# A change to a kernel

A Trainium2 kernel in Tile. Each change is traced through the code before it is run; then its result is given, and at the end why.

## The inputs

From the reference program:

~~~python
kernel_name = 'mk_sandwich_d2_jaxref_r8_d8c273'
~~~

The reference program's inputs, by name, type and shape:

~~~text
L0_attn_x: float32 [4, 1024, 128]
L0_attn_time_decay: float32 [128]
L0_attn_time_first: float32 [128]
L0_attn_time_shift: float32 [1, 1, 128]
L0_attn_Wk: float32 [128, 128]
L0_attn_Wv: float32 [128, 128]
L0_attn_Wr: float32 [128, 128]
L0_attn_Wck: float32 [512, 128]
L0_attn_Wcv: float32 [128, 512]
L0_attn_Wcr: float32 [128, 128]
L0_attn_ln1_w: float32 [128]
L0_attn_ln1_b: float32 [128]
L0_attn_ln2_w: float32 [128]
L0_attn_ln2_b: float32 [128]
L0_ffn_w_gate: float32 [16, 128]
L0_ffn_w1_e: float32 [16, 64, 128]
L0_ffn_w3_e: float32 [16, 64, 128]
L0_ffn_w2_e: float32 [16, 128, 64]
L0_ffn_w1_s: float32 [128, 128]
L0_ffn_w3_s: float32 [128, 128]
L0_ffn_w2_s: float32 [128, 128]
L1_attn_Wq: float32 [128, 128]
L1_attn_Wk: float32 [128, 128]
L1_attn_Wv: float32 [128, 128]
L1_attn_Wbeta: float32 [128, 32]
L1_attn_bbeta: float32 [32]
L1_attn_Wo: float32 [128, 128]
L1_attn_bo: float32 [128]
L1_attn_ln_gamma: float32 [128]
L1_attn_ln_beta: float32 [128]
L1_ffn_attn_norm_w: float32 [128]
L1_ffn_ffn_norm_w: float32 [128]
L1_ffn_wq: float32 [128, 128]
L1_ffn_wk: float32 [32, 128]
L1_ffn_wv: float32 [32, 128]
L1_ffn_wo: float32 [128, 128]
L1_ffn_gate_w: float32 [8, 128]
L1_ffn_expert_w: float32 [8, 128, 128]
~~~

## The kernel

This version passes the check below. Parts that the changes do not touch are left out, as marked.

~~~python
from contextlib import ExitStack
import numpy as np
import concourse.bass as bass
import concourse.tile as tile
from concourse import mybir
from concourse.masks import make_causal_mask, make_identity
from concourse._compat import with_exitstack
FP = mybir.dt.float32
BF = mybir.dt.bfloat16
AF = mybir.ActivationFunctionType
ALU = mybir.AluOpType
AX = mybir.AxisListType
PSUM = bass.MemoryType.PSUM
P = 128
NB = 4
T = 1024
CH = 512
NH = T // CH
NBLK = T // P
MASKED = -1.0e30
VECS = [
    "time_first", "time_shift", "ln1_w", "ln1_b", "ln2_w", "ln2_b", "bo", "ln_gamma",
    "ln_beta", "attn_norm_w", "ffn_norm_w", "bbeta0", "bbeta1",
]
VI = {n: i for i, n in enumerate(VECS)}
def r3(ap, a):
    return ap.rearrange("p (a b) -> p a b", a=a)
@with_exitstack
def sandwich(ctx: ExitStack, tc: tile.TileContext, x, vecs, cmats, rope, selb, wa, wb, wc, wd, out):
    nc = tc.nc
    const = ctx.enter_context(tc.tile_pool(name="const", bufs=1))
    pc = ctx.enter_context(tc.tile_pool(name="pc", bufs=2))
    for_ab = ExitStack()
    pb = for_ab.enter_context(tc.tile_pool(name="pb", bufs=1))
    pa = for_ab.enter_context(tc.tile_pool(name="pa", bufs=2))
    nc.scalar.preload_act_table_set("natural_log_exp_and_others")
    cm = const.tile([P, 4, P], FP, name="cm")
    nc.sync.dma_start(out=cm, in_=cmats.rearrange("p (a b) -> p a b", a=4))
    center, mean, blockones, selden = (cm[:, i, :] for i in range(4))
    vt = const.tile([P, len(VECS)], FP, name="vt")
    nc.sync.dma_start(out=vt, in_=vecs)
    def vec(name):
        i = VI[name]
        return vt[:, i : i + 1]
    xT = [const.tile([P, T], FP, name=f"xT{b}") for b in range(NB)]
    xtok = {}
    def load_x(b, h):
        xt = pa.tile([P, 4, P], FP, tag="xtok", name="xtok")
        nc.sync.dma_start(out=xt, in_=x[b, h * CH : (h + 1) * CH, :].rearrange("(n p) c -> p n c", p=P))
        xtok[b, h] = xt
    load_x(0, 0)
    wat = pa.tile([P, 12, P], FP, name="wat", bufs=1)
    nc.sync.dma_start(out=wat, in_=wa.rearrange("p (a b) -> p a b", a=12))
    load_x(0, 1)
    wbt = pb.tile([P, 3 * 1024 + 3 * 128 + 16], FP, name="wbt")
    nc.sync.dma_start(out=wbt, in_=wb)
    selt = pb.tile([16, 8, P], FP, name="selt")
    nc.sync.dma_start(out=selt, in_=selb.rearrange("e (c p) -> e c p", c=8))
    wct = pc.tile([P, 4 * P + 32], FP, name="wct", bufs=1)
    nc.sync.dma_start(out=wct, in_=wc)
    ident = const.tile([P, P], FP, name="ident")
    make_identity(nc, ident)
    def filled(val, name):
        t = const.tile([P, 1], FP, name=name)
        nc.gpsimd.memset(t, val)
        return t
    one = filled(1.0, "one")
    eps5 = filled(1e-5, "eps5")
    eps6 = filled(1e-6, "eps6")
    class Room:
        def __init__(self, pool, stage, bufs, sbuf=None):
            self.pool, self.stage, self.bufs, self.sbuf = pool, stage, bufs, sbuf
        def __call__(self, shape, name, dt=FP):
            return self.pool.tile(shape, dt, tag="mm" + self.stage, name=name, bufs=self.bufs)
        def scratch(self, tag, shape=(P, CH), bufs=2):
            return self.sbuf.tile(list(shape), FP, tag=tag, name=tag, bufs=bufs)
    def chunk(h):
        return slice(h * CH, (h + 1) * CH)
    def rstd(pp, var, eps, n=CH, tag="rs"):
        r = pp.scratch(tag, (P, n))
        nc.scalar.activation(r, var, AF.Ln, bias=eps)
        nc.scalar.activation(r, r, AF.Exp, scale=-0.5)
        return r
    def layernorm(pp, src, dst, w=None, bias=None, add_to=None):
        pc_ = pp([P, CH], "ln_c")
        nc.tensor.matmul(pc_, lhsT=center, rhs=src, start=True, stop=True)
        sq = pp.scratch("sq", bufs=1)
        nc.scalar.activation(sq, pc_, AF.Square)
        pv = pp([P, CH], "ln_v")
        nc.tensor.matmul(pv, lhsT=mean, rhs=sq, start=True, stop=True)
        rs = rstd(pp, pv, eps5)
        if add_to is not None:
            nc.vector.tensor_mul(rs, pc_, rs)
            nc.gpsimd.tensor_add(dst, add_to, rs)
        elif w is None:
            nc.vector.tensor_mul(dst, pc_, rs)
        else:
            nc.vector.scalar_tensor_tensor(rs, pc_, w, rs, op0=ALU.mult, op1=ALU.mult)
            nc.vector.tensor_scalar_add(dst, rs, bias)
    def rmsnorm(pp, src, dst, w):
        sq = pp.scratch("sq", bufs=1)
        nc.scalar.activation(sq, src, AF.Square)
        pv = pp([P, CH], "rms_v")
        nc.tensor.matmul(pv, lhsT=mean, rhs=sq, start=True, stop=True)
        rs = rstd(pp, pv, eps6)
        nc.vector.scalar_tensor_tensor(dst, src, w, rs, op0=ALU.mult, op1=ALU.mult)
    def sigmoid(dst, src, plus=0.0):
        nc.vector.tensor_scalar(dst, src, plus, -41.0, ALU.add, ALU.max)
        nc.scalar.activation(dst, dst, AF.Exp, scale=-1.0)
        nc.scalar.activation(dst, dst, AF.Ln, bias=one)
        nc.scalar.activation(dst, dst, AF.Exp, scale=-1.0)
    def project(pp, lhsT, rhs, name):
        ps = pp([P, CH], name)
        nc.tensor.matmul(ps, lhsT=lhsT, rhs=rhs, start=True, stop=True)
        return ps
    def topk(vals, nb, n_e, k, restart, pool):
        v8 = pool.tile([P, nb, 8], FP, name="v8")
        for n in range(nb):
            nc.vector.max(out=v8[:, n, :], in_=vals[:, n, :])
        shape = [P, nb, n_e]
        thr = v8[:, :, k - 1 : k].to_broadcast(shape)
        sel = pool.tile(shape, FP, name="sel")
        nc.vector.tensor_tensor(sel, vals, thr, op=ALU.is_gt)
        eq = pool.tile(shape, FP, name="eq")
        nc.vector.tensor_tensor(eq, vals, thr, op=ALU.is_equal)
        left = pool.tile([P, nb, 1], FP, name="left")
        nc.vector.tensor_reduce(left, sel, AX.X, ALU.add)
        nc.vector.tensor_scalar(left, left, -1.0, float(k), ALU.mult, ALU.add)
        nth = pool.tile(shape, FP, name="nth")
# ... lines 130 to 134 left out
        nc.vector.tensor_tensor(nth, nth, left.to_broadcast(shape), op=ALU.is_le)
# ... lines 136 to 138 left out
    def restarts(nb, n_e, pool, name):
        t = pool.tile([P, nb, n_e], FP, name=name, bufs=1)
        nc.gpsimd.memset(t, 1.0)
        nc.gpsimd.memset(t[:, :, 0:1], 0.0)
        return t
    def normalized(w, nb, n_e, plus, pool):
        s = pool.tile([P, nb, 1], FP, name="wsum")
        nc.vector.tensor_reduce(s, w, AX.X, ALU.add)
        if plus:
            nc.vector.tensor_scalar_add(s, s, plus)
        nc.vector.reciprocal(s, s)
        nc.vector.tensor_mul(w, w, s.to_broadcast([P, nb, n_e]))
    nfirst = const.tile([P, 1], FP, name="nfirst")
    nc.gpsimd.tensor_scalar_mul(nfirst, vec("time_first"), -1.0)
    def stage_a(b, pp):
        ts = vec("time_shift")
        x1 = pa.tile([P, T], FP, tag="x1", name="x1")
        h2 = pa.tile([P, T + 1], FP, tag="h2", name="h2", bufs=1)
        carry = pa.tile([P, 4], FP, tag="carry", name="carry")
# ... lines 158 to 161 left out
        def chained(tag, which, bufs=1):
            t = pa.tile([P, CH + 1], FP, tag=tag, name=tag, bufs=bufs)
            nc.gpsimd.tensor_copy(t[:, 0:1], carry[:, which : which + 1])
            return t
        def keep(t, which, h):
            if h + 1 < NH:
                nc.gpsimd.tensor_copy(carry[:, which : which + 1], t[:, CH : CH + 1])
        for h in range(NH):
# ... lines 170 to 180 left out
            xxx = pa.tile([P, CH], FP, tag="xxx", name="xxx")
            nc.gpsimd.tensor_sub(xxx, hs[:, 1:], hs[:, :CH])
            nc.vector.scalar_tensor_tensor(xxx, xxx, ts, hs[:, 1:], op0=ALU.mult, op1=ALU.add)
            k = pa.tile([P, CH], FP, tag="k", name="k")
            v = pa.tile([P, CH], FP, tag="v", name="v")
            r = pa.tile([P, CH], FP, tag="r", name="r", bufs=1)
# ... lines 187 to 192 left out
            d = pa.tile([P, CH], FP, tag="d", name="d", bufs=1)
# ... lines 194 to 221 left out
        for h in range(NH):
            c = chunk(h)
            now = h2[:, 1 + h * CH : 1 + (h + 1) * CH]
            xx2 = pa.tile([P, CH], FP, tag="xxx", name="xx2")
# ... lines 226 to 228 left out
            for j in range(4):
                kc = pa.tile([P, CH], FP, tag="kc", name="kc", bufs=4)
# ... lines 231 to 233 left out
            rc = pa.tile([P, CH], FP, tag="rc", name="rc", bufs=1)
# ... lines 235 to 241 left out
    tri = pb.tile([P, 4, 4], FP, name="tri")
# ... lines 243 to 251 left out
    def stage_b(b, pp):
        n1 = pb.tile([P, T], FP, tag="n1", name="n1")
# ... lines 254 to 258 left out
        s = pb.tile([P, NBLK, 16], FP, name="s")
        nc.vector.tensor_scalar_max(s, pg, -87.0)
        nc.scalar.activation(s, s, AF.Exp, scale=-1.0)
# ... lines 262 to 264 left out
        hi = pb.tile([P, NBLK * 4, 2], FP, name="hi")
        lo = pb.tile([P, NBLK * 4, 2], FP, name="lo")
# ... lines 267 to 269 left out
        best = pb.tile([P, NBLK * 4], FP, name="best")
        nc.vector.tensor_max(best, hi[:, :, 0], hi[:, :, 1])
        second = pb.tile([P, NBLK * 4], FP, name="second")
        nc.vector.tensor_tensor(second, hi[:, :, 0], hi[:, :, 1], op=ALU.min)
        other = pb.tile([P, NBLK * 4], FP, name="other")
# ... lines 275 to 280 left out
        gt = pb.tile(shape, FP, name="gt")
        nc.vector.tensor_tensor(gt, theirs, mine, op=ALU.is_gt)
        ge = pb.tile(shape, FP, name="ge")
# ... lines 284 to 286 left out
        allowed = pb.tile([P, NBLK, 4], FP, name="allowed")
        nc.vector.tensor_reduce(allowed, gt, AX.X, ALU.add)
        nc.vector.tensor_single_scalar(allowed, allowed, 2.0, op=ALU.is_lt)
        masked = pb.tile([P, NBLK, 16], FP, name="masked")
# ... lines 291 to 293 left out
        sel = topk(masked, NBLK, 16, 4, restart16, pb)
        nc.vector.tensor_mul(sel, sel, s)
        normalized(sel, NBLK, 16, 1e-6, pb)
        comb = pb.tile([16, T], FP, tag="comb", name="comb")
# ... lines 298 to 302 left out
        for h in range(NH):
            c = chunk(h)
            hid = []
            for j in range(9):
# ... lines 307 to 309 left out
                g = pb.tile([P, CH], FP, tag="g", name="g", bufs=2)
                sigmoid(g, pgate)
                nc.vector.tensor_mul(g, pgate, g)
                a = pb.tile([P, CH], FP, tag="hid", name="hid", bufs=10)
# ... lines 314 to 321 left out
            y = pb.tile([P, CH], FP, tag="g", name="y", bufs=2)
# ... lines 323 to 327 left out
    wrot = pc.tile([P, 2, P], FP, name="wrot", bufs=1)
# ... lines 329 to 333 left out
    wvrep = pc.tile([P, 8, P], FP, name="wvrep", bufs=1)
# ... lines 335 to 339 left out
    wbrep = pc.tile([P, 2, P], FP, name="wbrep", bufs=1)
# ... lines 341 to 345 left out
    into = pc.tile([P, 8, P], FP, name="into", bufs=1)
# ... lines 347 to 353 left out
    def stage_c(b, pp):
        behind = pc.tile([P, 2, 9], FP, tag="behind", name="behind")
        for h in range(NH):
            c = chunk(h)
            n2 = pc.tile([P, CH], FP, tag="n2", name="n2")
            phi = [pc.tile([P, CH], FP, tag=f"phi{i}", name=f"phi{i}") for i in range(2)]
            beta = [pc.tile([P, CH], FP, tag=f"beta{i}", name=f"beta{i}", bufs=1) for i in range(2)]
            turn = pc.tile([P, 2, CH], FP, tag="turn", name="turn", bufs=1)
# ... lines 362 to 364 left out
            for i in range(2):
                straight = project(pp, wqk[i], n2, "qk_ps")
                turned = project(pp, wrot[:, i, :], n2, "rot_ps")
                u = pc.tile([P, CH], FP, tag="u", name="u", bufs=1)
                w = pc.tile([P, CH], FP, tag="w", name="w", bufs=1)
# ... lines 370 to 381 left out
            qz = pc.tile([P, CH], FP, tag="qz", name="qz", bufs=1)
            for e in [8, 0, 1, 2, 3, 4, 5, 6, 7]:
                if e == 8:
                    kv = k
                else:
                    kv = pc.tile([P, CH], FP, tag="kv", name="kv")
                    nc.vector.tensor_mul(kv, project(pp, wvrep[:, e, :], n2, "v_ps"), k)
                st = [pc.tile([P, CH], FP, tag=f"st{i}", name=f"st{i}") for i in range(2)]
                for i in range(2):
                    before = behind[:, i, e : e + 1]
                    nc.vector.tensor_tensor_scan(
                        st[i], beta[i], kv, before if h else 0.0, op0=ALU.mult, op1=ALU.add,
                    )
                    if h + 1 < NH:
                        nc.gpsimd.tensor_copy(before, st[i][:, CH - 1 : CH])
                qs = pc.tile([P, CH], FP, tag="qs", name="qs")
                nc.gpsimd.tensor_add(qs, st[0], st[1])
                nc.vector.tensor_mul(qs, qs, q)
                if e == 8:
                    pd = project(pp, blockones, qs, "den_ps")
                    nc.vector.tensor_scalar_add(qz, pd, 1e-6)
                    nc.vector.reciprocal(qz, qz)
                else:
                    nc.tensor.matmul(pn, lhsT=into[:, e, :], rhs=qs, start=(e == 0), stop=(e == 7))
                yield
            nc.vector.tensor_mul(qz, pn, qz)
            po = project(pp, wo_c, qz, "o_ps")
            hh = pc.tile([P, CH], FP, tag="u", name="hh", bufs=1)
            nc.vector.scalar_tensor_tensor(hh, po, vec("bo"), n2, op0=ALU.add, op1=ALU.add)
            ho = pc.tile([P, CH], FP, tag="w", name="ho", bufs=1)
            layernorm(pp, hh, ho, vec("ln_gamma"), vec("ln_beta"))
            yield
            layernorm(pp, ho, xT[b][:, c], add_to=xT[b][:, c])
            yield
    def whole(steps):
        for _ in steps:
            pass
    with tc.tile_pool(name="pp1", bufs=1, space=PSUM) as psum:
# ... lines 420 to 431 left out
    pd = ctx.enter_context(tc.tile_pool(name="pd", bufs=2))
    pk = ctx.enter_context(tc.tile_pool(name="pk", bufs=1))
    dram = ctx.enter_context(tc.tile_pool(name="dram", bufs=2, space=bass.MemoryType.DRAM))
    psum = ctx.enter_context(tc.tile_pool(name="pp2", bufs=2, space=PSUM))
    scores, pp, room_f = Room(psum, "s", 2), Room(psum, "d", 2), Room(psum, "c", 2, pc)
    wdt = pk.tile([P, 128 + 32 + 32 + 512 + 8 + 1024], FP, name="wdt")
    nc.sync.dma_start(out=wdt, in_=wd)
    identb = pk.tile([P, P], BF, name="identb")
    nc.gpsimd.tensor_copy(identb, ident)
    later = pk.tile([P, P], BF, name="later")
    laterT = pk.tile([P, 4, P], BF, name="laterT")
    m = pk.tile([P, P], FP, tag="m", name="m")
    make_causal_mask(nc, m, MASKED)
    nc.gpsimd.tensor_copy(later, m)
    mt = pk.tile([P, P], FP, tag="m", name="mt")
    nc.gpsimd.memset(mt, 0.0)
    nc.gpsimd.affine_select(
        out=mt, in_=mt, compare_op=ALU.is_ge, fill=MASKED, base=0,
        pattern=[[1, P]], channel_multiplier=-1,
    )
    for r in range(4):
        nc.gpsimd.tensor_copy(laterT[:, r, :], mt)
    wv_d, wo_d, wgate_d = wdt[:, 160:192], r3(wdt[:, 192:704], 4), wdt[:, 704:712]
    wexp = wdt[:, 712:]
    restart8 = restarts(4, 8, pk, "restart8")
    QSCALE = float(1.0 / np.sqrt(8).astype(np.float32))
    KROWS, ROWS = 72, 75
    keys_r = [pk.tile([P, 4, T], BF, name=f"keys_r{i}") for i in range(2)]
    for kr in keys_r:
        nc.gpsimd.memset(kr[64:128], -1.0)
    def parts3(dst, src, first):
        left = pd.tile(list(src.shape), FP, tag="left3", name="left3", bufs=1)
        nc.gpsimd.tensor_sub(left, src, first)
        nc.gpsimd.tensor_copy(dst[:, 1], left)
        nc.gpsimd.tensor_sub(dst[:, 2], left, dst[:, 1])
    n3s, qrs, vas, drams = {}, {}, {}, {}
    def heads(b, h):
        c = chunk(h)
        if h == 0:
            vas[b] = pd.tile([P, NBLK, 4, 32], FP, tag="va", name="va")
            nc.gpsimd.memset(vas[b], 0.0)
            nc.gpsimd.memset(vas[b][:, :, :, 8:9], 1.0)
            drams[b] = (
                dram.tile([3, P, T], BF, tag="dq", name="dq"), dram.tile([3, 32, T], BF, tag="dk", name="dk"),
            )
        dq, dk = drams[b]
        n3 = n3s[b, h] = pd.tile([P, CH], FP, tag="n3", name="n3", bufs=4)
        layernorm(room_f, xT[b][:, c], n3)
        a = pd.tile([P, CH], FP, tag="a", name="a", bufs=1)
        rmsnorm(room_f, n3, a, vec("attn_norm_w"))
        yield
        for w, n, scale, to, name in (
            (wdt[:, 128:160], 32, 1.0, dk, "k"), (wdt[:, 0:128], P, QSCALE, dq, "q"),
        ):
            ps = room_f([n, CH], name + "_ps")
            nc.tensor.matmul(ps, lhsT=w, rhs=a, start=True, stop=True)
            whole_ = pd.tile([n, CH], FP, tag="whole", name=name + "w", bufs=1)
            part = pd.tile([n, 3, CH], BF, tag="part", name=name + "p", bufs=1)
            nc.scalar.activation(part[:, 0], ps, AF.Copy, scale=scale)
            nc.scalar.activation(whole_, ps, AF.Copy, scale=scale)
            parts3(part, whole_, part[:, 0])
            nc.sync.dma_start(out=to.rearrange("i p t -> p i t")[:, :, c], in_=part)
            yield
        pv = room_f([P, 4, 32], "v_ps")
        for j in range(4):
            nc.tensor.matmul(pv[:, j, :], lhsT=a[:, j * P : (j + 1) * P], rhs=wv_d, start=True, stop=True)
        for j in range(4):
            nc.vector.tensor_copy(vas[b][:, h * 4 + j, :, 0:8], r3(pv[:, j, :], 4))
        yield
    def spread(b, h):
        c = chunk(h)
        dq, dk = drams[b]
        kr = keys_r[b % 2]
        qr = qrs[b, h] = pd.tile([P, 16, CH], BF, tag="qr", name="qr")
        for i in range(3):
            for j in range(3):
                rows = slice((3 * i + j) * 8, (3 * i + j + 1) * 8)
                nc.sync.dma_start(out=kr[rows, :, c], in_=dk[j].rearrange("(g d) t -> d g t", d=8)[:, :, c])
                nc.sync.dma_start(out=qr[rows, :, :], in_=dq[i].rearrange("(h d) t -> d h t", d=8)[:, :, c])
    def maxima(b, i):
        qr, kr = qrs[b, i // 4], keys_r[b % 2]
        tb = slice(i % 4 * P, (i % 4 + 1) * P)
        n_s = (i + 1) * P
        ms = pd.tile([P, 16], FP, tag="ms", name="ms", bufs=3)
        in_bank = min(8, CH // n_s) if n_s <= CH else 0
        def unit(h0):
            sc = scores([P, 2 * CH], "sc")
            if in_bank:
                n = min(2 * in_bank, 16)
                for k in range(n):
                    o = (k // in_bank) * CH + (k % in_bank) * n_s
                    h = h0 + k
                    nc.tensor.matmul(
                        sc[:, o : o + n_s], lhsT=qr[0:KROWS, h, tb], rhs=kr[0:KROWS, h // 4, 0:n_s],
                        start=(k % in_bank == 0), stop=False, skip_group_check=True,
                    )
                    nc.tensor.matmul(
                        sc[:, o + n_s - P : o + n_s], lhsT=identb, rhs=later, start=False, stop=True,
                        skip_group_check=True,
                    )
                view = r3(sc, 2)[:, :, : in_bank * n_s].rearrange("p a (k s) -> p a k s", s=n_s)
                nc.vector.tensor_reduce(r3(ms[:, h0 : h0 + n], 2), view, AX.X, ALU.max)
            else:
                for c0 in range(0, n_s, CH):
                    w = min(CH, n_s - c0)
                    last = c0 + w == n_s
                    nc.tensor.matmul(
                        sc[:, c0 : c0 + w], lhsT=qr[0:KROWS, h0, tb], rhs=kr[0:KROWS, h0 // 4, c0 : c0 + w],
                        start=True, stop=not last,
                    )
                    if last:
                        nc.tensor.matmul(sc[:, n_s - P : n_s], lhsT=identb, rhs=later, start=False, stop=True)
                nc.vector.tensor_reduce(ms[:, h0 : h0 + 1], sc[:, :n_s], AX.X, ALU.max)
        def rows():
            mp = pd.tile([P, 3, 16], BF, tag="mp", name="mp", bufs=3)
            left = pd.tile([P, 16], FP, tag="ml", name="ml", bufs=3)
            nc.vector.tensor_copy(mp[:, 0], ms)
            nc.vector.tensor_sub(left, ms, mp[:, 0])
            nc.vector.tensor_copy(mp[:, 1], left)
            nc.vector.tensor_sub(mp[:, 2], left, mp[:, 1])
            pm = pp([48, P], "m_ps", BF)
            nc.tensor.transpose(pm, mp.rearrange("p i h -> p (i h)"), identb)
            mt = pd.tile([48, P], BF, tag="mt", name="mt", bufs=3)
            nc.vector.tensor_copy(mt, pm)
            for k in range(3):
                nc.sync.dma_start(out=qr[KROWS + k : KROWS + k + 1, :, tb], in_=mt[16 * k : 16 * k + 16, :])
        return [lambda h0=h0: unit(h0) for h0 in range(0, 16, 2 * in_bank or 1)] + [rows]
    box = [None]
    def weighted(b, i):
        qr, kr, va = qrs[b, i // 4], keys_r[b % 2], vas[b]
        tb = slice(i % 4 * P, (i % 4 + 1) * P)
        pav = pp([P, CH], "av")
        held = []
        def product():
            j, gp, pr = held.pop(0)
            for gg in range(2):
                g = 2 * gp + gg
                nc.tensor.matmul(
                    pav[32 * g : 32 * g + 32, :], lhsT=va[:, j, g, :], rhs=pr[:, gg, :],
                    start=(j == 0), stop=(j == i),
                )
        def unit(j, gp):
            sc = scores([P, 2 * CH], "sc")
            for gg in range(2):
                g = 2 * gp + gg
                nc.tensor.matmul(
                    sc[:, gg * CH : (gg + 1) * CH], lhsT=kr[0:ROWS, g, j * P : (j + 1) * P],
                    rhs=qr[0:ROWS, 4 * g : 4 * g + 4, tb], start=True, stop=(j < i),
                )
            if j == i:
                for gg in range(2):
                    nc.tensor.matmul(
                        sc[:, gg * CH : (gg + 1) * CH], lhsT=identb, rhs=laterT.rearrange("p r t -> p (r t)"),
                        start=False, stop=True,
                    )
            pr = pd.tile([P, 2, CH], FP, tag="pr", name="pr", bufs=4)
            nc.scalar.activation(pr.rearrange("p a t -> p (a t)"), sc, AF.Exp)
            held.append((j, gp, pr))
            if len(held) > 2:
                product()
        def finish():
            while held:
                product()
            av = pd.tile([P, CH], FP, tag="avs", name="av_sb", bufs=1)
            nc.vector.tensor_copy(av, pav)
            pden = project(pp, selden, av, "den_ps")
            rden = pd.tile([P, CH], FP, tag="rden", name="rden", bufs=1)
            nc.scalar.activation(rden, pden, AF.Ln)
            nc.scalar.activation(rden, rden, AF.Exp, scale=-1.0)
            if i % 4 == 0:
                box[0] = pd.tile([P, 4, CH], FP, tag="oT", name="oT", bufs=1)
            oT = box[0]
            nc.vector.tensor_mul(oT[:, :, (i % 4) * P : (i % 4 + 1) * P], r3(av, 4), r3(rden, 4))
            if i % 4 == 3:
                n3 = n3s[b, i // 4]
                po = pp([P, CH], "wo_ps")
                for r in range(4):
                    nc.tensor.matmul(po, lhsT=wo_d[:, r, :], rhs=oT[:, r, :], start=(r == 0), stop=(r == 3))
                nc.vector.tensor_add(n3, po, n3)
        return [lambda j=j, gp=gp: unit(j, gp) for j in range(i + 1) for gp in range(2)] + [finish]
    def experts(b, h):
        hT = n3s[b, h]
        n4 = pd.tile([P, CH], FP, tag="n4", name="n4", bufs=1)
        rmsnorm(room_f, hT, n4, vec("ffn_norm_w"))
        pg = room_f([P, 4, 8], "gate_ps")
        for n in range(4):
            nc.tensor.matmul(pg[:, n, :], lhsT=n4[:, n * P : (n + 1) * P], rhs=wgate_d, start=True, stop=True)
        lg = pd.tile([P, 4, 8], FP, name="lg")
        nc.vector.tensor_copy(lg, pg)
        yield
        sel = topk(lg, 4, 8, 2, restart8, pd)
        top = pd.tile([P, 4, 1], FP, name="top")
        nc.vector.tensor_reduce(top, lg, AX.X, ALU.max)
        nc.vector.tensor_sub(lg, lg, top.to_broadcast([P, 4, 8]))
        nc.scalar.activation(lg, lg, AF.Exp)
        nc.vector.tensor_mul(sel, sel, lg)
        normalized(sel, 4, 8, 0.0, pd)
        yield
        acc = pd.tile([P, 4, P], FP, tag="accs", name="accs", bufs=1)
        mv = pd.tile([P, 4, 2], FP, name="mv")
        for j in range(4):
            tb = slice(j * P, (j + 1) * P)
            py = scores([P, 8, P], "y")
            for half in range(2):
                nc.tensor.matmul(
                    py[:, half * 4 : half * 4 + 4, :], lhsT=n4[:, tb], rhs=wexp[:, half * CH : (half + 1) * CH],
                    start=True, stop=True,
                )
            ph = room_f([P, P], "h_t")
            nc.tensor.transpose(ph, hT[:, tb], ident)
            nc.scalar.copy(acc[:, j, :], ph)
            for e in range(8):
                nc.vector.scalar_tensor_tensor(
                    acc[:, j, :], py[:, e, :], sel[:, j, e : e + 1], acc[:, j, :], op0=ALU.mult, op1=ALU.add,
                )
            stats = pd.tile([P, 6], FP, name="stats", bufs=3)
            nc.vector.bn_stats(stats, acc[:, j, :])
            nc.vector.bn_aggr(mv[:, j, :], stats)
            yield
        rs = rstd(room_f, mv[:, :, 1], eps5, 4, "rs4")
        px = room_f([P, 4, P], "x_t")
        for j in range(4):
            n = h * 4 + j
            nc.tensor.transpose(px[:, j, :], xT[b][:, n * P : (n + 1) * P], ident)
            nc.vector.tensor_scalar(
                acc[:, j, :], acc[:, j, :], mv[:, j, 0:1], rs[:, j : j + 1], ALU.subtract, ALU.mult,
            )
        nc.vector.tensor_add(acc, px, acc)
        nc.sync.dma_start(
            out=out[b, h * CH : (h + 1) * CH, :].rearrange("(n p) c -> p n c", p=P), in_=acc,
        )
        yield
    AHEAD = 2
    blocks = [(b, i) for b in range(NB) for i in range(NBLK)]
    def front(b):
        if b >= 2:
            yield from stage_c(b, room_f)
        for h in range(NH):
            yield from heads(b, h)
            if h == 0 or b == 0:
                spread(b, h)
    def units_of(n):
        first = weighted(*blocks[n])
        second = maxima(*blocks[n + AHEAD]) if n + AHEAD < len(blocks) else []
        done = 0
        for k, u in enumerate(first):
            yield u
            while done < len(second) and (done + 1) * len(first) <= (k + 1) * len(second):
                yield second[done]
                done += 1
        yield from second[done:]
    FRONT = {0: 10, 1: 10, 2: 38, 3: 38}
    UNTIL = 5
# ... lines 685 to 690 left out
    for n, (b, i) in enumerate(blocks):
# ... lines 692 to 697 left out
        for u in units_of(n):
            u()
            if behind_it:
                if next(behind_it[0], True):
                    behind_it.pop(0)
            if n_front:
                u_done += 1
                while f_done * n_units < u_done * n_front and f_done < n_front:
                    f_done += 1
                    next(coming, None)
        if i == UNTIL - 1 + 1:
            whole(coming)
        if i % 4 == 3:
            behind_it.append(experts(b, i // 4))
    for steps in behind_it:
        whole(steps)
def _constants():
    cmats = np.zeros((P, 4, P), np.float32)
    cmats[:, 0, :] = np.eye(P, dtype=np.float32) - np.float32(1 / P)
    cmats[:, 1, :] = np.float32(1 / P)
    head = np.arange(P) // 8
    cmats[:, 2, :] = head[:, None] == head[None, :]
    for g in range(4):
        cmats[32 * g + 8, 3, 32 * g : 32 * g + 32] = 1.0
    inv = np.float32(1.0) / np.power(np.float32(10000.0), np.arange(0, 8, 2, dtype=np.float32) / np.float32(8))
    freq = np.arange(T, dtype=np.float32)[:, None] * inv.astype(np.float32)[None, :]
    cos, sin = np.cos(freq).T, np.sin(freq).T
    rope = np.zeros((P, 2, T), np.float32)
    for p in range(P):
        rope[p, 0] = cos[p % 4]
        rope[p, 1] = sin[p % 4] if p % 8 >= 4 else -sin[p % 4]
    selb = np.zeros((16, 8, P), np.float32)
    for e in range(16):
        selb[e, e // 2, (e % 2) * 64 : (e % 2) * 64 + 64] = 1.0
    return cmats.reshape(P, -1), rope.reshape(P, -1), selb.reshape(16, -1)
def _arrays(i):
    cmats, rope, selb = _constants()
    a = {n: np.asarray(v) for n, v in i.items()}
    L0, F0, L1, F1 = "L0_attn_", "L0_ffn_", "L1_attn_", "L1_ffn_"
    bbeta = a[L1 + "bbeta"].reshape(16, 2)
    by_name = {
        "time_first": a[L0 + "time_first"], "time_shift": a[L0 + "time_shift"].reshape(P),
        "ln1_w": a[L0 + "ln1_w"], "ln1_b": a[L0 + "ln1_b"], "ln2_w": a[L0 + "ln2_w"], "ln2_b": a[L0 + "ln2_b"],
        "bo": a[L1 + "bo"], "ln_gamma": a[L1 + "ln_gamma"], "ln_beta": a[L1 + "ln_beta"],
        "attn_norm_w": a[F1 + "attn_norm_w"], "ffn_norm_w": a[F1 + "ffn_norm_w"],
        "bbeta0": np.repeat(bbeta[:, 0], 8), "bbeta1": np.repeat(bbeta[:, 1], 8),
    }
    def rows(w):
        return w.reshape(-1, P, w.shape[1]).transpose(1, 0, 2).reshape(P, -1)
    wa = [a[L0 + "Wk"].T, a[L0 + "Wv"].T, a[L0 + "Wr"].T, a[L0 + "Wck"].T, rows(a[L0 + "Wcv"].T), a[L0 + "Wcr"].T]
    wb = [
        a[F0 + "w1_e"].reshape(1024, P).T, a[F0 + "w3_e"].reshape(1024, P).T,
        rows(a[F0 + "w2_e"].transpose(0, 2, 1).reshape(1024, P)),
        a[F0 + "w1_s"].T, a[F0 + "w3_s"].T, a[F0 + "w2_s"].T, a[F0 + "w_gate"].T,
    ]
    wc = [a[L1 + "Wq"], a[L1 + "Wk"], a[L1 + "Wv"], a[L1 + "Wo"], a[L1 + "Wbeta"]]
    wo = np.zeros((4, 32, 4, P), np.float32)
    wo[:, :8] = a[F1 + "wo"].T.reshape(4, 4, 8, P).transpose(0, 2, 1, 3)
    wd = [
        a[F1 + "wq"].T, a[F1 + "wk"].T, a[F1 + "wv"].T, wo.reshape(P, -1), a[F1 + "gate_w"].T,
        a[F1 + "expert_w"].reshape(1024, P).T,
    ]
    return {
        "x": a[L0 + "x"], "vecs": np.stack([by_name[n] for n in VECS], axis=1), "cmats": cmats, "rope": rope,
        "selb": selb, **{n: np.concatenate(w, axis=1) for n, w in (("wa", wa), ("wb", wb), ("wc", wc), ("wd", wd))},
    }
def kernel(**inputs):
    import concourse.bacc as _bacc
    from concourse.bass_utils import run_bass_kernel_spmd as _run
    nc = _bacc.Bacc("TRN2", target_bir_lowering=False, num_devices=1)
    arrays, args = {}, []
    for name, a in _arrays(inputs).items():
        a = np.ascontiguousarray(a)
        arrays[f"in_{name}_dram"] = a
        args.append(nc.dram_tensor(f"in_{name}_dram", a.shape, mybir.dt.from_np(a.dtype), kind="ExternalInput").ap())
    out = nc.dram_tensor("out_0_dram", (NB, T, P), FP, kind="ExternalOutput").ap()
# ... lines 774 to 778 left out
~~~

## The check

Each version is built for the chip and then run in the instruction-level simulator with its race detector on. The run must end, and the outputs must be finite and agree with the reference within bounds. A version can fail by a data race, a semaphore race, a deadlock, NaN or inf, wrong values, a read of memory that it has not written, or a refusal by the build. The simulator fills memory that was never written with NaN and refuses most reads of bytes that still belong to an earlier tile. Tile gives a tile its slot at its first write; tiles of one tag take their slots in the order in which the code first writes them, while other ready work may be reordered; a deadlock over slots is found when the kernel is built.

## Change 1, to the kernel above

~~~diff
--- before.py
+++ after.py
@@ -34,9 +34,9 @@
     pb = for_ab.enter_context(tc.tile_pool(name="pb", bufs=1))
     pa = for_ab.enter_context(tc.tile_pool(name="pa", bufs=2))
     nc.scalar.preload_act_table_set("natural_log_exp_and_others")
-    cm = const.tile([P, 4, P], FP, name="cm")
-    nc.sync.dma_start(out=cm, in_=cmats.rearrange("p (a b) -> p a b", a=4))
-    center, mean, blockones, selden = (cm[:, i, :] for i in range(4))
+    cm = const.tile([P, 3, P], FP, name="cm")
+    nc.sync.dma_start(out=cm, in_=cmats.rearrange("p (a b) -> p a b", a=3))
+    center, mean, blockones = (cm[:, i, :] for i in range(3))
     vt = const.tile([P, len(VECS)], FP, name="vt")
     nc.sync.dma_start(out=vt, in_=vecs)
     def vec(name):
@@ -67,6 +67,7 @@
     one = filled(1.0, "one")
     eps5 = filled(1e-5, "eps5")
     eps6 = filled(1e-6, "eps6")
+    eps11 = filled(1e-11, "eps11")
     class Room:
         def __init__(self, pool, stage, bufs, sbuf=None):
             self.pool, self.stage, self.bufs, self.sbuf = pool, stage, bufs, sbuf
@@ -434,25 +435,21 @@
     dram = ctx.enter_context(tc.tile_pool(name="dram", bufs=2, space=bass.MemoryType.DRAM))
     psum = ctx.enter_context(tc.tile_pool(name="pp2", bufs=2, space=PSUM))
     scores, pp, room_f = Room(psum, "s", 2), Room(psum, "d", 2), Room(psum, "c", 2, pc)
-    wdt = pk.tile([P, 128 + 32 + 32 + 512 + 8 + 1024], FP, name="wdt")
+    wdt = pk.tile([P, 128 + 32 + 32 + 128 + 8 + 1024], FP, name="wdt")
     nc.sync.dma_start(out=wdt, in_=wd)
     identb = pk.tile([P, P], BF, name="identb")
     nc.gpsimd.tensor_copy(identb, ident)
-    later = pk.tile([P, P], BF, name="later")
-    laterT = pk.tile([P, 4, P], BF, name="laterT")
-    m = pk.tile([P, P], FP, tag="m", name="m")
+    later = pk.tile([P, 4, P], BF, name="later")
+    m = pk.tile([P, P], FP, name="m")
     make_causal_mask(nc, m, MASKED)
-    nc.gpsimd.tensor_copy(later, m)
-    mt = pk.tile([P, P], FP, tag="m", name="mt")
-    nc.gpsimd.memset(mt, 0.0)
-    nc.gpsimd.affine_select(
-        out=mt, in_=mt, compare_op=ALU.is_ge, fill=MASKED, base=0,
-        pattern=[[1, P]], channel_multiplier=-1,
-    )
-    for r in range(4):
-        nc.gpsimd.tensor_copy(laterT[:, r, :], mt)
-    wv_d, wo_d, wgate_d = wdt[:, 160:192], r3(wdt[:, 192:704], 4), wdt[:, 704:712]
-    wexp = wdt[:, 712:]
+    for k in range(4):
+        nc.gpsimd.tensor_copy(later[:, k, :], m)
+    wv_d, wo_d, wgate_d = wdt[:, 160:192], wdt[:, 192:320], wdt[:, 320:328]
+    wexp = r3(wdt[:, 328:], 8)
+    wmean = pk.tile([P, 8, 1], FP, name="wmean")
+    nc.vector.tensor_reduce(wmean, wexp, AX.X, ALU.add)
+    nc.vector.tensor_scalar_mul(wmean, wmean, 1.0 / P)
+    nc.gpsimd.tensor_sub(wexp, wexp, wmean.to_broadcast([P, 8, P]))
     restart8 = restarts(4, 8, pk, "restart8")
     QSCALE = float(1.0 / np.sqrt(8).astype(np.float32))
     KROWS, ROWS = 72, 75
@@ -464,7 +461,7 @@
         nc.gpsimd.tensor_sub(left, src, first)
         nc.gpsimd.tensor_copy(dst[:, 1], left)
         nc.gpsimd.tensor_sub(dst[:, 2], left, dst[:, 1])
-    n3s, qrs, vas, drams = {}, {}, {}, {}
+    n3s, qrs, vas, drams, sums = {}, {}, {}, {}, {}
     def heads(b, h):
         c = chunk(h)
         if h == 0:
@@ -476,9 +473,17 @@
             )
         dq, dk = drams[b]
         n3 = n3s[b, h] = pd.tile([P, CH], FP, tag="n3", name="n3", bufs=4)
-        layernorm(room_f, xT[b][:, c], n3)
         a = pd.tile([P, CH], FP, tag="a", name="a", bufs=1)
-        rmsnorm(room_f, n3, a, vec("attn_norm_w"))
+        ln_c = project(room_f, center, xT[b][:, c], "ln_c")
+        sq = room_f.scratch("sq", bufs=1)
+        nc.scalar.activation(sq, ln_c, AF.Square)
+        ln_v = project(room_f, mean, sq, "ln_v")
+        rs = rstd(room_f, ln_v, eps5)
+        nc.vector.tensor_mul(n3, ln_c, rs)
+        both = room_f.scratch("rs")
+        nc.scalar.activation(both, ln_v, AF.Ln, bias=eps11, scale=1.0 + 1e-6)
+        nc.scalar.activation(both, both, AF.Exp, scale=-0.5)
+        nc.vector.scalar_tensor_tensor(a, ln_c, vec("attn_norm_w"), both, op0=ALU.mult, op1=ALU.mult)
         yield
         for w, n, scale, to, name in (
             (wdt[:, 128:160], 32, 1.0, dk, "k"), (wdt[:, 0:128], P, QSCALE, dq, "q"),
@@ -513,23 +518,23 @@
         tb = slice(i % 4 * P, (i % 4 + 1) * P)
         n_s = (i + 1) * P
         ms = pd.tile([P, 16], FP, tag="ms", name="ms", bufs=3)
-        in_bank = min(8, CH // n_s) if n_s <= CH else 0
+        in_bank = CH // n_s if n_s <= CH else 0
         def unit(h0):
             sc = scores([P, 2 * CH], "sc")
             if in_bank:
                 n = min(2 * in_bank, 16)
+                view = r3(sc, 2)[:, :, : in_bank * n_s].rearrange("p a (k s) -> p a k s", s=n_s)
                 for k in range(n):
-                    o = (k // in_bank) * CH + (k % in_bank) * n_s
-                    h = h0 + k
+                    bank, place, h = k // in_bank, k % in_bank, h0 + k
                     nc.tensor.matmul(
-                        sc[:, o : o + n_s], lhsT=qr[0:KROWS, h, tb], rhs=kr[0:KROWS, h // 4, 0:n_s],
-                        start=(k % in_bank == 0), stop=False, skip_group_check=True,
+                        view[:, bank, place, :], lhsT=qr[0:KROWS, h, tb], rhs=kr[0:KROWS, h // 4, 0:n_s],
+                        start=(place == 0), stop=False, skip_group_check=True,
                     )
-                    nc.tensor.matmul(
-                        sc[:, o + n_s - P : o + n_s], lhsT=identb, rhs=later, start=False, stop=True,
-                        skip_group_check=True,
-                    )
-                view = r3(sc, 2)[:, :, : in_bank * n_s].rearrange("p a (k s) -> p a k s", s=n_s)
+                    if place == in_bank - 1:
+                        nc.tensor.matmul(
+                            view[:, bank, :, n_s - P :], lhsT=identb, rhs=later[:, :in_bank, :],
+                            start=False, stop=True, skip_group_check=True,
+                        )
                 nc.vector.tensor_reduce(r3(ms[:, h0 : h0 + n], 2), view, AX.X, ALU.max)
             else:
                 for c0 in range(0, n_s, CH):
@@ -540,7 +545,9 @@
                         start=True, stop=not last,
                     )
                     if last:
-                        nc.tensor.matmul(sc[:, n_s - P : n_s], lhsT=identb, rhs=later, start=False, stop=True)
+                        nc.tensor.matmul(
+                            sc[:, n_s - P : n_s], lhsT=identb, rhs=later[:, 0, :], start=False, stop=True,
+                        )
                 nc.vector.tensor_reduce(ms[:, h0 : h0 + 1], sc[:, :n_s], AX.X, ALU.max)
         def rows():
             mp = pd.tile([P, 3, 16], BF, tag="mp", name="mp", bufs=3)
@@ -556,18 +563,16 @@
             for k in range(3):
                 nc.sync.dma_start(out=qr[KROWS + k : KROWS + k + 1, :, tb], in_=mt[16 * k : 16 * k + 16, :])
         return [lambda h0=h0: unit(h0) for h0 in range(0, 16, 2 * in_bank or 1)] + [rows]
-    box = [None]
     def weighted(b, i):
         qr, kr, va = qrs[b, i // 4], keys_r[b % 2], vas[b]
         tb = slice(i % 4 * P, (i % 4 + 1) * P)
         pav = pp([P, CH], "av")
         held = []
-        def product():
-            j, gp, pr = held.pop(0)
-            for gg in range(2):
-                g = 2 * gp + gg
+        def products():
+            (j, pr0), (_, pr1) = held.pop(0), held.pop(0)
+            for g in range(4):
                 nc.tensor.matmul(
-                    pav[32 * g : 32 * g + 32, :], lhsT=va[:, j, g, :], rhs=pr[:, gg, :],
+                    pav[32 * g : 32 * g + 32, :], lhsT=va[:, j, g, :], rhs=(pr0, pr1)[g // 2][:, g % 2, :],
                     start=(j == 0), stop=(j == i),
                 )
         def unit(j, gp):
@@ -576,40 +581,48 @@
                 g = 2 * gp + gg
                 nc.tensor.matmul(
                     sc[:, gg * CH : (gg + 1) * CH], lhsT=kr[0:ROWS, g, j * P : (j + 1) * P],
-                    rhs=qr[0:ROWS, 4 * g : 4 * g + 4, tb], start=True, stop=(j < i),
+                    rhs=qr[0:ROWS, 4 * g : 4 * g + 4, tb], start=True, stop=True,
                 )
+            pr = pd.tile([P, 2, CH], FP, tag="pr", name="pr", bufs=6)
+            nc.scalar.activation(pr.rearrange("p a t -> p (a t)"), sc, AF.Exp)
             if j == i:
-                for gg in range(2):
-                    nc.tensor.matmul(
-                        sc[:, gg * CH : (gg + 1) * CH], lhsT=identb, rhs=laterT.rearrange("p r t -> p (r t)"),
-                        start=False, stop=True,
-                    )
-            pr = pd.tile([P, 2, CH], FP, tag="pr", name="pr", bufs=4)
-            nc.scalar.activation(pr.rearrange("p a t -> p (a t)"), sc, AF.Exp)
-            held.append((j, gp, pr))
-            if len(held) > 2:
-                product()
+                every = pr.rearrange("p a (r t) -> p (a r) t", r=4)
+                nc.gpsimd.affine_select(
+                    out=every, in_=every, compare_op=ALU.is_ge, fill=0.0, base=0,
+                    pattern=[[0, 8], [1, P]], channel_multiplier=-1,
+                )
+            held.append((j, pr))
+            if len(held) > 3:
+                products()
         def finish():
             while held:
-                product()
-            av = pd.tile([P, CH], FP, tag="avs", name="av_sb", bufs=1)
+                products()
+            av = pd.tile([P, CH], FP, tag="avs", name="av_sb")
             nc.vector.tensor_copy(av, pav)
-            pden = project(pp, selden, av, "den_ps")
-            rden = pd.tile([P, CH], FP, tag="rden", name="rden", bufs=1)
-            nc.scalar.activation(rden, pden, AF.Ln)
-            nc.scalar.activation(rden, rden, AF.Exp, scale=-1.0)
             if i % 4 == 0:
-                box[0] = pd.tile([P, 4, CH], FP, tag="oT", name="oT", bufs=1)
-            oT = box[0]
-            nc.vector.tensor_mul(oT[:, :, (i % 4) * P : (i % 4 + 1) * P], r3(av, 4), r3(rden, 4))
-            if i % 4 == 3:
-                n3 = n3s[b, i // 4]
-                po = pp([P, CH], "wo_ps")
-                for r in range(4):
-                    nc.tensor.matmul(po, lhsT=wo_d[:, r, :], rhs=oT[:, r, :], start=(r == 0), stop=(r == 3))
-                nc.vector.tensor_add(n3, po, n3)
+                sums[b, i // 4] = dram.tile([4, 9, 4, CH], FP, tag="sums", name="sums")
+            to = sums[b, i // 4]
+            for g in range(4):
+                nc.sync.dma_start(out=to[g][:, :, tb], in_=r3(av[32 * g : 32 * g + 9, :], 4))
         return [lambda j=j, gp=gp: unit(j, gp) for j in range(i + 1) for gp in range(2)] + [finish]
+    def project_out(b, h):
+        n3, of = n3s[b, h], sums.pop((b, h))
+        num = pd.tile([P, CH], FP, tag="num", name="num", bufs=1)
+        den = pd.tile([P, CH], FP, tag="den", name="den", bufs=1)
+        for g in range(4):
+            rows = slice(32 * g, 32 * g + 32)
+            nc.sync.dma_start(out=num[rows, :], in_=of[g, 0:8].rearrange("d r t -> r d t"))
+            nc.sync.dma_start(out=den[rows, :], in_=of[g, 8].unsqueeze(1).to_broadcast([4, 8, CH]))
+        nc.scalar.activation(den, den, AF.Ln)
+        nc.scalar.activation(den, den, AF.Exp, scale=-1.0)
+        nc.gpsimd.tensor_mul(num, num, den)
+        yield
+        po = project(pp, wo_d, num, "wo_ps")
+        nc.vector.tensor_add(n3, po, n3)
+        yield
     def experts(b, h):
+        yield from project_out(b, h)
+        c = chunk(h)
         hT = n3s[b, h]
         n4 = pd.tile([P, CH], FP, tag="n4", name="n4", bufs=1)
         rmsnorm(room_f, hT, n4, vec("ffn_norm_w"))
@@ -627,38 +640,37 @@
         nc.vector.tensor_mul(sel, sel, lg)
         normalized(sel, 4, 8, 0.0, pd)
         yield
-        acc = pd.tile([P, 4, P], FP, tag="accs", name="accs", bufs=1)
-        mv = pd.tile([P, 4, 2], FP, name="mv")
-        for j in range(4):
-            tb = slice(j * P, (j + 1) * P)
-            py = scores([P, 8, P], "y")
-            for half in range(2):
-                nc.tensor.matmul(
-                    py[:, half * 4 : half * 4 + 4, :], lhsT=n4[:, tb], rhs=wexp[:, half * CH : (half + 1) * CH],
-                    start=True, stop=True,
-                )
-            ph = room_f([P, P], "h_t")
-            nc.tensor.transpose(ph, hT[:, tb], ident)
-            nc.scalar.copy(acc[:, j, :], ph)
-            for e in range(8):
-                nc.vector.scalar_tensor_tensor(
-                    acc[:, j, :], py[:, e, :], sel[:, j, e : e + 1], acc[:, j, :], op0=ALU.mult, op1=ALU.add,
-                )
-            stats = pd.tile([P, 6], FP, name="stats", bufs=3)
-            nc.vector.bn_stats(stats, acc[:, j, :])
-            nc.vector.bn_aggr(mv[:, j, :], stats)
+        pt = room_f([8, CH], "comb_ps")
+        for n in range(4):
+            nc.tensor.transpose(pt[:, n * P : (n + 1) * P], sel[:, n, :], ident)
+        comb = pd.tile([8, CH], FP, tag="last", name="comb", bufs=1)
+        nc.scalar.copy(comb, pt)
+        row = dram.tile([8, CH], FP, tag="row", name="row")
+        nc.sync.dma_start(out=row, in_=comb)
+        yield
+        y = room_f([P, CH], "y")
+        nc.tensor.matmul(y, lhsT=center, rhs=hT, start=True, stop=False)
+        for e in range(8):
+            every = pd.tile([P, CH], FP, tag="every", name="every", bufs=3)
+            nc.sync.dma_start(out=every, in_=row[e].partition_broadcast(P))
+            share = pd.tile([P, CH], FP, tag="share", name="share")
+            nc.gpsimd.tensor_mul(share, n4, every)
+            nc.tensor.matmul(y, lhsT=wexp[:, e, :], rhs=share, start=False, stop=(e == 7))
             yield
-        rs = rstd(room_f, mv[:, :, 1], eps5, 4, "rs4")
+        nc.scalar.copy(n4, y)
+        sq = room_f.scratch("sq", bufs=1)
+        nc.scalar.activation(sq, n4, AF.Square)
+        rs = rstd(room_f, project(room_f, mean, sq, "ln_v"), eps5)
+        nc.gpsimd.tensor_mul(rs, n4, rs)
+        nc.gpsimd.tensor_add(rs, rs, xT[b][:, c])
+        yield
         px = room_f([P, 4, P], "x_t")
         for j in range(4):
-            n = h * 4 + j
-            nc.tensor.transpose(px[:, j, :], xT[b][:, n * P : (n + 1) * P], ident)
-            nc.vector.tensor_scalar(
-                acc[:, j, :], acc[:, j, :], mv[:, j, 0:1], rs[:, j : j + 1], ALU.subtract, ALU.mult,
-            )
-        nc.vector.tensor_add(acc, px, acc)
+            nc.tensor.transpose(px[:, j, :], rs[:, j * P : (j + 1) * P], ident)
+        last = pd.tile([P, 4, P], FP, tag="last", name="last", bufs=1)
+        nc.scalar.copy(last, px)
         nc.sync.dma_start(
-            out=out[b, h * CH : (h + 1) * CH, :].rearrange("(n p) c -> p n c", p=P), in_=acc,
+            out=out[b, h * CH : (h + 1) * CH, :].rearrange("(n p) c -> p n c", p=P), in_=last,
         )
         yield
     AHEAD = 2
@@ -712,13 +724,11 @@
     for steps in behind_it:
         whole(steps)
 def _constants():
-    cmats = np.zeros((P, 4, P), np.float32)
+    cmats = np.zeros((P, 3, P), np.float32)
     cmats[:, 0, :] = np.eye(P, dtype=np.float32) - np.float32(1 / P)
     cmats[:, 1, :] = np.float32(1 / P)
     head = np.arange(P) // 8
     cmats[:, 2, :] = head[:, None] == head[None, :]
-    for g in range(4):
-        cmats[32 * g + 8, 3, 32 * g : 32 * g + 32] = 1.0
     inv = np.float32(1.0) / np.power(np.float32(10000.0), np.arange(0, 8, 2, dtype=np.float32) / np.float32(8))
     freq = np.arange(T, dtype=np.float32)[:, None] * inv.astype(np.float32)[None, :]
     cos, sin = np.cos(freq).T, np.sin(freq).T
@@ -751,10 +761,8 @@
         a[F0 + "w1_s"].T, a[F0 + "w3_s"].T, a[F0 + "w2_s"].T, a[F0 + "w_gate"].T,
     ]
     wc = [a[L1 + "Wq"], a[L1 + "Wk"], a[L1 + "Wv"], a[L1 + "Wo"], a[L1 + "Wbeta"]]
-    wo = np.zeros((4, 32, 4, P), np.float32)
-    wo[:, :8] = a[F1 + "wo"].T.reshape(4, 4, 8, P).transpose(0, 2, 1, 3)
     wd = [
-        a[F1 + "wq"].T, a[F1 + "wk"].T, a[F1 + "wv"].T, wo.reshape(P, -1), a[F1 + "gate_w"].T,
+        a[F1 + "wq"].T, a[F1 + "wk"].T, a[F1 + "wv"].T, a[F1 + "wo"].T, a[F1 + "gate_w"].T,
         a[F1 + "expert_w"].reshape(1024, P).T,
     ]
     return {
~~~

### Trace

1. Hunks in order.
- `cm` goes from `[P,4,P]` to `[P,3,P]`, `selden` goes, and `eps11` is added.
- `wdt` shrinks to 1352 columns, `later` becomes `[P,4,P]`, `laterT` and `mt` go, and `wexp` is centred in place through `wmean`.
- `heads` fuses the two norms and takes a second `rs` scratch.
- `maxima` issues one mask matmul per bank.
- `weighted` masks after Exp with `affine_select`, `pr` has 6 slots, and products run in pairs. Sums go to the DRAM tag `sums`.
- `project_out` is new, with `num` and `den`.
- `experts` accumulates `y` in the `mmc` tag across yields, and adds `row`, `every`, `share` and `last`.
- `_constants` and `_arrays` follow these layouts.

2. Do the weight offsets agree? 128+32+32+128+8+1024 = 1352. `wo_d` is 192:320, `wgate_d` 320:328, `wexp` 328:1352. The host list is wq, wk, wv, wo.T, gate, experts, in the same widths. `cmats` is 3·128 wide and is viewed with a=3. These close.

3. Is centring `wexp` sound? Its layout is [input, expert, output]. `tensor_reduce(wmean, wexp, AX.X, ALU.add)` times 1/P is the mean over outputs, so each expert's output has mean zero. `center` on `hT` removes the other part of the mean. Then `mean` over squares of `y` is the variance. GpSimd reads and writes SBUF only, and Tile orders it after the DMA and the reduce.

4. Fused norm: with v the variance, n3 = c(v+1e-5)^-½ and its mean square is v/(v+1e-5). The second norm gives c·(v(1+1e-6)+1e-11)^-½. The code has `bias=eps11, scale=1.0 + 1e-6`, which matches. `eps11` is filled by memset before use. `rs` and `both` take the two slots of tag `rs`.

5. `maxima`.
- i=0: n_s=128, in_bank=4, n=8. Places 0..3 fill columns 0..511 of each bank. `start` is set at place 0 only, so places 1..3 find clear bits and overwrite. The mask then writes `view[:, bank, :, 0:]`, shape [128,4,128], against `later[:, :4, :]`, 512 columns in one bank.
- i=1: in_bank=2, mask output [128,2,128] at step 256, and rhs has two copies.
- i=3: in_bank=1, n=2. i=7 takes the other branch with `later[:, 0, :]`.

The Trainium skill's PSUM page says a matmul without first_mm adds where the bit is set, and all masked columns are set by then. No second `start` falls within an open group.

6. `weighted`: partition p is the key, t the query. `pattern=[[0, 8], [1, P]], channel_multiplier=-1` keeps t−p≥0, and `every` has shape [128,8,128], as a stride 512 and r stride 128 merge. Could Exp overflow at future positions before the fill? Scores come from normed rows; the printed code gives no weight scale, so a small doubt stays, but the overwritten value reaches no product. Values are replaced, not multiplied by zero.

7. Held products: i=0 appends 2 entries, and `finish` pops both. i=1: after the fourth unit `len(held) > 3` pops the pair j=0, leaving j=1. i=7 has 16 entries, always popped as gp 0 then gp 1 of one j. At most 4 `pr` are live, under 6. `start=(j == 0)` is per quadrant g, and zero regions are per quadrant.

8. Sums: `av[32g:32g+9]` viewed [9,4,128] goes to `to[g][:, :, tb]`, [9,4,128]. Four blocks fill all 512 columns before `experts` is appended at i%4==3. `num` row 32g+8r+d takes `of[g, d, r]`; the `wo.T` row for head 4g+r is (4g+r)·8+d, equal. `den` repeats row 8 over d. The out shape [32,512] meets in shape [4,8,512]; the kernel already issues a DMA of `mt` [16,128] into [1,16,128], so unequal ranks with equal order build. All 128 rows of both tiles are written.

9. `sums`: those of (b,0) are read in the first `experts` step, during block 4. The third tile is first written at block 0 of the next b, later in the code.

10. PSUM tag `mmc` has two slots. `y` is held over eight yields, while `stage_c` for b≥2 holds `pn` in the same tag. Is there a cycle? With both held, the next `v_ps` waits. The remaining work of `y` needs `every`, `share`, `wexp` and `n4`, none in `mmc` and none fed by the front. So later matmuls of `y` are ready, `nc.scalar.copy(n4, y)` releases it, and `v_ps` follows. The same holds for `ln_c` with `ln_v`, and `straight` with `turned`.

11. Could `ln_c` and `ln_v` hold both slots while `n3` waits on a release that needs `y`? The fourth live `n3` has its own slot. The second new one, (b+1,1), needs (b-1,1) released. Block 0 has 3+9=12 units and block 1 has 5+9=14, and `experts` reaches the `y` start at about its sixth step, in block 0. `heads(b+1, 1)` comes in the second half of the front's steps. The order avoids the cycle. Tag `mmd`: `po` waits on `num`, which depends only on finished blocks.

12. `experts` values: `sel[:, n, :]` [128,8] transposes to [8,128], four in a bank with nothing accumulating. `row[e]` is broadcast over partitions, so `share` is n4 times the token's weight. `wexp[:, e, :]` as lhsT gives [output, token]. `y` has `start` at `center` and `stop` at e=7. `comb` and `last` share a one-slot tag, and `comb` is released by the DMA to `row` well before `last`.

13. SBUF, phase two, in bytes.
- const: 1536+64+16384+512+160 = 18656.
- pc, printed tiles: weights 12416, `behind` 192, `n2` 4096, phi 8192, beta 4096, `turn` 4096, u and w 4096, `qz` 2048, `kv` 4096, `st` 8192, `qs` 4096, `sq` 2048, `rs` 4096 = 61760.
- pd: va 8192, n3 8192, a, whole and left3 6144, part 3072, qr 32768, ms/mp/ml/mt 1440, pr 24576, avs 4096, num, den and n4 6144, routing tiles 1472, last 2048, every 6144, share 4096 = 108384.
- pk: 5408+256+1024+512+32+128+16384 = 23744.

The sum is 212544, against about 208 KiB: about 300 bytes remain. Lines left out of `stage_c` might hold another tile; that cannot be settled. `q` and `k` there are not seen as allocated, and `phi0`, `phi1` fit their role.

14. Weighing: no certain fault follows. The riskiest points are the margin of about 300 bytes and the held `y` in `mmc`. The latter is closed because `nc.tensor.matmul(y, lhsT=wexp[:, e, :], rhs=share, ...)` needs no further `mmc` slot, and neither does `nc.scalar.copy(n4, y)`, which then releases `y`. The riskiest new access is `num` from `of`, closed by the four `finish` writes. The forecast is a pass, with a build refusal over space as the main alternative.

Verdict before the run: it passes the check (chance of passing: 77 in 100).

### Result

The version passed the check. It also gave the right result on a Trainium2 chip.

## Why change 1 passed

A near version deadlocked:

~~~text
DeadlockException: Deadlock detected!
Tile va_8412 (needed by I-8413, InstMemset from kernel.py::469) is waiting for a slot of tag 'va' (without tag= or offset=, a tile's tag is its name) of pool 'pd' (bufs=2); all of that tag's slots are held by va_4003, va_6458.
Tile ln_v_5715 (needed by I-5716, InstMatmult from kernel.py::115) is waiting for a slot of tag 'mmc' of pool 'pp2' (bufs=2); all of that tag's slots are held by num_ps_5626, y_5562.
Tile turn_7401 (needed by I-7402, InstDMACopy from kernel.py::363) is waiting for a slot of tag 'turn' (without tag= or offset=, a tile's tag is its name) of pool 'pc' (bufs=1); all of that tag's slots are held by turn_6018.
[cut]
~~~

From that version to this one:

~~~diff
--- before.py
+++ after.py
@@ -658,8 +658,9 @@
             nc.tensor.matmul(y, lhsT=wexp[:, e, :], rhs=share, start=False, stop=(e == 7))
             yield
+        nc.scalar.copy(n4, y)
         sq = room_f.scratch("sq", bufs=1)
-        nc.scalar.activation(sq, y, AF.Square)
+        nc.scalar.activation(sq, n4, AF.Square)
         rs = rstd(room_f, project(room_f, mean, sq, "ln_v"), eps5)
-        nc.vector.tensor_mul(rs, y, rs)
+        nc.gpsimd.tensor_mul(rs, n4, rs)
         nc.gpsimd.tensor_add(rs, rs, xT[b][:, c])
         yield
~~~

The easiest place to break is `y`, which holds one of the two `mmc` slots across eight yields, while `stage_c` can hold the other as `num_ps` through its `e` loop. The matmuls of `y` need only SBUF operands, so they can finish. Then `nc.scalar.copy(n4, y)` is the last read of `y` and frees its slot before `ln_v` asks for one. `n4` is free to reuse, since its last `share` product has already been formed.

The near version had no such copy. Both the Square and the final `nc.vector.tensor_mul(rs, y, rs)` read `y`, and the latter waits for `rs`, which comes from `ln_v`. So `y` could not be released before `ln_v` had a slot. The message shows this: `ln_v_5715` waits for `mmc`, held by `num_ps_5626` and `y_5562`. Likely, `num_ps` could not finish because its later `v_ps` tiles take `mmc` slots after `ln_v` in code order. The waits on `va` and `turn` likely follow from the stopped front and block work.

The rule is the stated slot rule together with the code: when a tag is full, at least one tile that holds a slot of it must be releasable without another slot of that tag. The pass on the chip was run.

The trace in hindsight. Step 10 decided it: it paired `y` with `pn`, found that the remaining work of `y` takes no `mmc` slot, and named `nc.scalar.copy(n4, y)` as the release. It did not spell out that the copy does not wait for `ln_v`, while in the near version the last read of `y` does. Recounted, block 0 has 12 units, block 1 has 14, and the listed tiles sum to 212544 bytes, about 300 below the space of about 208 KiB. Step 13 rests on left-out lines of `stage_c` and guesses that `q` and `k` add nothing; the pass settles that the space fits, not the exact total. It also shows that, for the checked inputs, any Exp overflow of the kind step 6 doubted did no harm.

To carry over. When PSUM tiles of two interleaved generators are held across yields in one two-slot tag, check that the last read of at least one of them can be reached without another tile of that tag.
